# A change to a kernel

A Trainium2 kernel in raw Bass. Each change is traced through the code before it is run; then its result is given, and at the end why.

## The inputs

From the reference program:

~~~python
kernel_name = 'mk_decoder_preln_d2_seqx_r4_160f4c'
~~~

The reference program's inputs, by name, type and shape:

~~~text
x: float32 [8, 256, 256]
ctx_768: float32 [8, 256, 192]
mask_BxS2_bk0: bool [8, 256]
L0_attn_in_proj_w: float32 [1024, 256]
L0_attn_conv_w: float32 [512, 4]
L0_attn_conv_b: float32 [512]
L0_attn_x_proj_w: float32 [96, 512]
L0_attn_dt_proj_w: float32 [512, 64]
L0_attn_dt_proj_b: float32 [512]
L0_attn_A_log: float32 [512, 16]
L0_attn_D: float32 [512]
L0_attn_conv_w_b: float32 [512, 4]
L0_attn_conv_b_b: float32 [512]
L0_attn_x_proj_w_b: float32 [96, 512]
L0_attn_dt_proj_w_b: float32 [512, 64]
L0_attn_dt_proj_b_b: float32 [512]
L0_attn_A_b_log: float32 [512, 16]
L0_attn_D_b: float32 [512]
L0_attn_out_proj_w: float32 [256, 512]
L0_xattn_ln1_g: float32 [256]
L0_xattn_ln1_b: float32 [256]
L0_xattn_ln2_g: float32 [192]
L0_xattn_ln2_b: float32 [192]
L0_xattn_Wq: float32 [256, 256]
L0_xattn_bq: float32 [256]
L0_xattn_Wk: float32 [192, 256]
L0_xattn_bk: float32 [256]
L0_xattn_Wv: float32 [192, 256]
L0_xattn_bv: float32 [256]
L0_xattn_Wo: float32 [256, 256]
L0_xattn_bo: float32 [256]
L0_ffn_weight: float32 [256, 256]
L1_attn_W_DQ: float32 [256, 32]
L1_attn_b_DQ: float32 [32]
L1_attn_W_UQ: float32 [32, 1024]
L1_attn_b_UQ: float32 [1024]
L1_attn_W_DKV: float32 [256, 32]
L1_attn_b_DKV: float32 [32]
L1_attn_W_UK: float32 [32, 1024]
L1_attn_b_UK: float32 [1024]
L1_attn_W_UV: float32 [32, 1024]
L1_attn_b_UV: float32 [1024]
L1_attn_W_QR: float32 [32, 256]
L1_attn_b_QR: float32 [256]
L1_attn_W_KR: float32 [256, 32]
L1_attn_b_KR: float32 [32]
L1_attn_W_O: float32 [1024, 256]
L1_attn_b_O: float32 [256]
L1_xattn_ln_x_g: float32 [192]
L1_xattn_ln_x_b: float32 [192]
L1_xattn_ln_l_g: float32 [256]
L1_xattn_ln_l_b: float32 [256]
L1_xattn_qn_g: float32 [64]
L1_xattn_kn_g: float32 [64]
L1_xattn_Wq: float32 [256, 256]
L1_xattn_Wkv: float32 [512, 192]
L1_xattn_Wlkv: float32 [512, 256]
L1_xattn_Wo: float32 [256, 256]
L1_xattn_bo: float32 [256]
L1_ffn_U1: float32 [256, 64]
L1_ffn_V1: float32 [64, 1024]
L1_ffn_b1: float32 [1024]
L1_ffn_U2: float32 [1024, 64]
L1_ffn_V2: float32 [64, 256]
L1_ffn_b2: float32 [256]
~~~

## The kernel

This version passes the check below. Parts that the changes do not touch are left out, as marked.

~~~python
from contextlib import ExitStack
import concourse.bass as bass
from concourse import mybir
F32 = mybir.dt.float32
U8 = mybir.dt.uint8
ALU = mybir.AluOpType
ACT = mybir.ActivationFunctionType
AX_X = mybir.AxisListType.X
P = 128
NBATCH, SEQ, DM = 8, 256, 256
TILES = NBATCH * SEQ // P
EPS = 1e-5
DIN, NSTATE, TAPS, RANK = 512, 16, 4, 64
CH = DIN // P
HALVES = 2
HB = NBATCH // HALVES
HT = HB * SEQ
HTILES = HT // P
# ... lines 19 to 43 left out
def mamba_block(nc, dram, x_sb, ident, shared, load_next):
    with ExitStack() as ctx:
        def sb(name, shape, dt=F32):
            return ctx.enter_context(nc.sbuf_tensor(name, shape, dt))
        def sem(name):
            return ctx.enter_context(nc.semaphore(name))
        own = carve(shared, MAMBA_SHARED)
        in_w = own["in_w"]
        xp_w = own["xp_w"]
        dt_w = own["dt_w"]
        out_w = sb("out_w", [P, CH, DM])
        cols = sb("cols", [P, 2, NCOLS])
        a_neg = sb("a_neg", [P, 2, CH * NSTATE])
# ... lines 57 to 69 stand in the diff
        gate = sb("gate", [P, CH, HT])
        xc_fwd = sb("xc_fwd", [P, CH, HT])
        xc_tail = own["xc_tail"]
        xc = [[xc_fwd[:, c, :] for c in range(CH)],
              [xc_tail[:, 0, :], xc_tail[:, 1, :], norm_t[:, 0, :], norm_t[:, 1, :]]]
        delta = work
        gated = work
        du = sb("du", [P, CH, HT])
        xdbl = own["xdbl"]
        bc = sb("bc", [P, 2, 2, HT])
        decay = sb("decay", [P, 2, HT])
        inject = sb("inject", [P, 2, HT])
        state = sb("state", [P, 2, HT])
        readout = sb("readout", [P, 2, HT])
        inject_of = [inject[:, 0, :], inject[:, 1, :], xc_fwd[:, 0, :], xc_fwd[:, 1, :]]
        h_of = [state[:, 0, :], state[:, 1, :], xc_fwd[:, 2, :], xc_fwd[:, 3, :]]
        soft_ln = [inject[:, 0, :], inject[:, 1, :], state[:, 0, :], state[:, 1, :]]
        soft_w = [readout[:, 0, :], readout[:, 1, :], decay[:, 0, :], decay[:, 1, :]]
        psum = ctx.enter_context(nc.psum_tensor("mamba_psum", [P, CH, 2 * BANK], F32))
        bc_dram = nc.dram_tensor("bc_rows", [2, 2 * NSTATE, HT], F32, kind="Internal").ap()
        names = """x_loaded ident_loaded cols_loaded in_w_loaded w_loaded pads_zero xdbl_zero consts_set a_exped a_ready diag_ready stats_done mean_ready
            vareps_ready rstd_ready norm_ready tr_ready norm_t_ready inproj_ready xpad_read gate_read
# ... lines 92 to 98 stand in the diff
        banks = psum[:, :, :].rearrange("p c n -> p (c n)")
        block = ctx.enter_context(nc.Block())
        def direction(hf, d):
            return hf * 2 + d
        Y_ADDS = NSTATE * CH + 2
        STRIPS = 4
        SCANS = STRIPS + NSTATE * CH
        def by_batch(ap):
            return ap.rearrange("p (b l) -> p b l", b=HB)
        @block.sync
        def _(sp):
            x_tiles = dram["x"].rearrange("(t p) d -> p t d", p=P)
            sp.dma_start(cols[:, :, :], dram["mamba_cols"]).then_inc(s["cols_loaded"], 16)
            sp.dma_start(ident[:, :], dram["ident"]).then_inc(s["ident_loaded"], 16)
            for hf in range(HALVES):
                lo, hi = hf * HTILES, (hf + 1) * HTILES
                sp.dma_start(x_sb[:, lo:hi, :], x_tiles[:, lo:hi, :]).then_inc(s["x_loaded"], 16)
            sp.dma_start(in_w[:, :, :], dram["in_w"].rearrange("(c p) n -> p c n", p=P)).then_inc(s["in_w_loaded"], 16)
            sp.dma_start(xp_w[:, :, :, :], dram["xp_w"].rearrange("d (c p) n -> p d c n", p=P)).then_inc(s["w_loaded"], 16)
            sp.dma_start(dt_w[:, :, :], dram["dt_w"].rearrange("d p n -> p d n")).then_inc(s["w_loaded"], 16)
            sp.dma_start(out_w[:, :, :], dram["out_w"].rearrange("(c p) n -> p c n", p=P)).then_inc(s["w_loaded"], 16)
            def load_row(kind, slot, d, n):
                rows = bc_dram[d].rearrange("(k n) t -> n k t", k=2)[:, kind:kind + 1, :]
                src = (rows[n:n + 1] if isinstance(n, int) else rows[bass.ds(n, 1)]).partition_broadcast(P)
                sp.dma_start(bc[:, slot, kind:kind + 1, :], src.rearrange("p a k t -> p (a k) t")).then_inc(bc_loaded[kind][slot], 16)
            with sp.Fori(0, HALVES) as hf:
                for d in range(2):
                    sp.wait_ge(s["xdbl_ready"], direction(hf, d) * 2 + 2)
                    sp.dma_start(bc_dram[d], xdbl[RANK:XD, d, :]).then_inc(s["bc_stored"], 16)
                    sp.wait_ge(s["bc_stored"], direction(hf, d) * 16 + 16)
                    for k in range(2):
                        if d:
                            sp.wait_ge(s["inject_ready"], direction(hf, d) * (NSTATE * CH) - (1 - k) * CH)
                        load_row(0, k, d, k)
                    for k in range(2):
                        if d:
                            sp.wait_ge(s["readout_ready"], direction(hf, d) * (NSTATE * CH) - (1 - k) * CH)
                        load_row(1, k, d, k)
                    with sp.Fori(0, NSTATE // 2 - 1) as j:
                        for k in range(2):
                            used = direction(hf, d) * (NSTATE * CH) + j * (2 * CH) + (k + 1) * CH
                            sp.wait_ge(s["inject_ready"], used)
                            load_row(0, k, d, j * 2 + (2 + k))
                            sp.wait_ge(s["readout_ready"], used)
                            load_row(1, k, d, j * 2 + (2 + k))
            sp.wait_ge(s["readout_ready"], HALVES * 2 * NSTATE * CH - 2 * CH)
            load_next(sp)
        @block.gpsimd
        def _(pool):
            pool.memset(pow_c[:, 0, :], EPS).then_inc(s["consts_set"], 1)
# ... lines 149 to 160 stand in the diff
                        pool.wait_ge(s["sp_corr"], dirs * CH + c + 1)
                        pool.tensor_tensor(delta[:, c, :], delta[:, c, :], soft_w[c], ALU.subtract).then_inc(s["sp_diff_pool"], 1)
                    pool.wait_ge(s["delta_ready"], dirs * CH + 1)
                    pool.wait_ge(s["y_added"], dirs * Y_ADDS + 1)
                    pool.tensor_tensor(du[:, 0, :], delta[:, 0, :], xc[d][0], ALU.mult).then_inc(s["du_pool"], 1)
                    with pool.Fori(0, NSTATE // 2) as j:
                        for k in range(2):
                            pool.wait_ge(bc_loaded[0][k], dirs * (8 * NSTATE) + j * 16 + 16)
                            for c in range(CH):
                                if k == 0:
                                    if c == 0:
                                        pool.wait_ge(s["du_pool"], dirs + 1)
                                    else:
                                        pool.wait_ge(s["du_dve"], dirs * (CH - 1) + c)
# ... lines 175 to 180 stand in the diff
            act.activation(a_exp[:, :, :], cols[:, :, C_ALOG:NCOLS], ACT.Exp).then_inc(s["a_exped"], 1)
            with act.Fori(0, HALVES) as hf:
                def conv_first(d, c):
                    at = PAD * 2 if d else 0
                    act.activation(by_batch(xc[d][c]), xpad[:, c, :, at:at + SEQ],
                                   ACT.Identity, bias=cols[:, d, C_CONVB + c:C_CONVB + c + 1],
                                   scale=cols[:, d, C_CONVW + TAPS * c:C_CONVW + TAPS * c + 1]).then_inc(s["conv_first"], 1)
                def conv_silu(d, c):
                    act.wait_ge(s["conv_sum_ready"], direction(hf, d) * CH + c + 1)
                    act.activation(xc[d][c], xc[d][c], ACT.Silu).then_inc(s["xc_ready"], 1)
                def gate_silu(c):
                    act.wait_ge(s["inproj_ready"], hf * (2 * CH) + CH + c + 1)
                    act.activation(gate[:, c, :], sums[c], ACT.Silu).then_inc(s["gate_read"], 1)
                def save_xdbl(d):
                    for b in range(2):
                        act.wait_ge(s["xproj_ready"], direction(hf, d) * 2 + b + 1)
                        src = sums[CH - 1 if d else 0][0:XD, b * BANK:(b + 1) * BANK]
                        act.activation(xdbl[0:XD, d, b * BANK:(b + 1) * BANK], src, ACT.Copy).then_inc(s["xdbl_ready"], 1)
                act.wait_ge(s["tr_ready"], hf * 2 + 2)
                act.activation(norm_t[:, 1, :], sums[1], ACT.Copy).then_inc(s["norm_t_ready"], 1)
                act.wait_ge(s["pads_zero"], 2)
                for c in range(CH):
                    act.wait_ge(s["inproj_ready"], hf * (2 * CH) + c + 1)
                    act.activation(xpad_mid[:, c, :, :], by_batch(sums[c]), ACT.Copy).then_inc(s["xpad_read"], 1)
# ... lines 205 to 222 left out
                for d in range(2):
                    dirs = direction(hf, d)
                    if d:
                        for c in range(0, CH, 2):
                            act.wait_ge(s["y_added"], dirs * Y_ADDS - (CH - 1 - c))
                            act.activation(xpad_mid[:, c, :, :], by_batch(sums[c]), ACT.Copy).then_inc(s["y_saved_act"], 1)
                    def relu_abs(c):
                        act.wait_ge(s["dtproj_ready"], dirs * CH + c + 1)
                        bias = cols[:, d, C_DTB + c:C_DTB + c + 1]
                        act.activation(delta[:, c, :], sums[c], ACT.Relu, bias=bias).then_inc(s["sp_relu"], 1)
                        if d:
                            act.wait_ge(s["readout_ready"], dirs * (NSTATE * CH))
                        act.activation(soft_ln[c], sums[c], ACT.Abs, bias=bias).then_inc(s["sp_abs"], 1)
                    def exponential(c):
                        act.wait_ge(s["sp_abs"], dirs * CH + c + 1)
                        act.activation(du[:, c, :], soft_ln[c], ACT.Exp, scale=-1.0).then_inc(s["sp_exp"], 1)
# ... lines 239 to 246 left out
                    for c in range(CH):
                        act.wait_ge(s["sp_exp"], dirs * CH + c + 1)
                        act.activation(soft_ln[c], du[:, c, :], ACT.Ln, bias=1.0).then_inc(s["sp_ln"], 1)
                    if d == 0:
                        save_xdbl(1)
                    act.wait_ge(s["a_ready"], 1)
                    lo, hi = (1, SEQ) if d == 0 else (0, SEQ - 1)
                    with act.Fori(0, NSTATE // 2) as j:
                        for k in range(2):
                            for c in range(CH):
                                step = k * CH + c
                                if k == 0:
                                    act.wait_ge(s["delta_ready"], dirs * CH + c + 1)
# ... lines 260 to 265 stand in the diff
            with pe.Fori(0, HALVES) as hf:
                def x_proj(d):
                    for b in range(2):
                        for c in range(CH):
                            last = pe.matmul(sums[CH - 1 if d else 0][0:XD, b * BANK:(b + 1) * BANK], xp_w[:, d, c, :],
                                             xc[d][c][:, b * BANK:(b + 1) * BANK], start=c == 0, stop=c == CH - 1)
                        last.then_inc(s["xproj_ready"], 1)
                for c in range(2):
                    for t in range(HTILES):
                        pe.wait_ge(s["norm_ready"], hf * HTILES + t + 1)
                        last = pe.transpose(sums[c][:, t * P:(t + 1) * P], normed[:, t, c * P:(c + 1) * P], ident[:, :])
                    last.then_inc(s["tr_ready"], 1)
                pe.wait_ge(s["in_w_loaded"], 16)
                pe.wait_ge(s["norm_t_ready"], hf * 2 + 2)
                for m in range(2 * CH):
                    if m >= CH:
                        pe.wait_ge(s["xpad_read"], hf * CH + m - CH + 1)
                    for b in range(2):
                        for c in range(2):
                            last = pe.matmul(sums[m % CH][:, b * BANK:(b + 1) * BANK], in_w[:, c, m * P:(m + 1) * P],
                                             norm_t[:, c, b * BANK:(b + 1) * BANK], start=c == 0, stop=c == 1)
                    last.then_inc(s["inproj_ready"], 1)
                pe.wait_ge(s["xdbl_zero"], 1)
                pe.wait_ge(s["xc_ready"], direction(hf, 0) * CH + CH)
                pe.wait_ge(s["gate_read"], hf * CH + 1)
                pe.wait_ge(s["w_loaded"], 48)
                x_proj(0)
                for d in range(2):
                    dirs = direction(hf, d)
                    for c in range(CH):
# ... lines 296 to 302 left out
                        for b in range(2):
                            last = pe.matmul(sums[c][:, b * BANK:(b + 1) * BANK], dt_w[:, d, c * P:(c + 1) * P],
                                             xdbl[:, d, b * BANK:(b + 1) * BANK], start=True, stop=True)
                        last.then_inc(s["dtproj_ready"], 1)
                    pe.wait_ge(s["diag_ready"], 2 * CH)
                    for c in range(CH):
# ... lines 309 to 314 left out
                        for b in range(2):
                            cut = slice(b * BANK, (b + 1) * BANK)
                            last = pe.matmul(sums[c][:, cut], d_diag[:, d, c, :], xc[d][c][:, cut],
                                             start=True, stop=False, skip_group_check=True)
                            if d:
                                y_fwd = xpad_mid[:, c, b * HB // 2:(b + 1) * HB // 2, :]
                                last = pe.matmul(sums[c][:, cut], ident[:, :], y_fwd, start=False, stop=False, skip_group_check=True)
                        if c >= 2:
                            last.then_inc(s["y_added"], 1)
                    with pe.Fori(0, NSTATE // 2) as j:
                        for k in range(2):
                            for c in range(CH):
                                pe.wait_ge(s["readout_ready"], dirs * (NSTATE * CH) + j * (2 * CH) + k * CH + c + 1)
                                for b in range(2):
# ... lines 329 to 342 stand in the diff
            dve.wait_ge(s["cols_loaded"], 16)
            dve.wait_ge(s["ident_loaded"], 16)
            dve.wait_ge(s["a_exped"], 1)
            dve.tensor_scalar(a_neg[:, :, :], a_exp[:, :, :], -1.0, None, ALU.mult).then_inc(s["a_ready"], 1)
            for d in range(2):
# ... lines 348 to 365 stand in the diff
                    dirs = direction(hf, d)
                    for c in range(CH):
                        dve.wait_ge(s["conv_first"], dirs * CH + c + 1)
                        acc = by_batch(xc[d][c])
                        for k in range(1, TAPS):
                            at = PAD * 2 - k if d else k
                            if k > 1:
                                dve.wait_ge(s["conv_step"], dirs * (CH * 2) + c * 2 + k - 1)
                            w = cols[:, d, C_CONVW + TAPS * c + k:C_CONVW + TAPS * c + k + 1]
                            step = dve.scalar_tensor_tensor(out=acc, in0=xpad[:, c, :, at:at + SEQ], scalar=w, in1=acc,
                                                            op0=ALU.mult, op1=ALU.add)
                            step.then_inc(s["conv_sum_ready"] if k == TAPS - 1 else s["conv_step"], 1)
                for d in range(2):
                    dirs = direction(hf, d)
                    if d:
                        for c in range(1, CH, 2):
                            dve.wait_ge(s["y_added"], dirs * Y_ADDS - (CH - 1 - c))
                            dve.tensor_copy(xpad_mid[:, c, :, :], by_batch(sums[c])).then_inc(s["y_saved_dve"], 1)
                    for c in range(CH):
                        dve.wait_ge(s["sp_exp"], dirs * CH + c + 1)
                        dve.tensor_scalar(soft_w[c], du[:, c, :], 1.0, None, ALU.add).then_inc(s["sp_w"], 1)
                        dve.wait_ge(s["sp_w"], dirs * CH + c + 1)
                        dve.scalar_tensor_tensor(out=soft_w[c], in0=soft_w[c], scalar=1.0,
                                                 in1=du[:, c, :], op0=ALU.subtract, op1=ALU.subtract).then_inc(s["sp_corr"], 1)
                        if c % 2:
                            dve.wait_ge(s["sp_corr"], dirs * CH + c + 1)
                            dve.tensor_tensor(delta[:, c, :], delta[:, c, :], soft_w[c], ALU.subtract).then_inc(s["sp_diff_dve"], 1)
# ... lines 393 to 398 left out
                    for c in range(CH):
                        dve.wait_ge(s["sp_diff_dve" if c % 2 else "sp_diff_pool"], dirs * (CH // 2) + c // 2 + 1)
                        dve.wait_ge(s["sp_ln"], dirs * CH + c + 1)
                        dve.tensor_tensor(delta[:, c, :], delta[:, c, :], soft_ln[c], ALU.add).then_inc(s["delta_ready"], 1)
                        if c:
                            dve.wait_ge(s["delta_ready"], dirs * CH + c + 1)
                            dve.tensor_tensor(du[:, c, :], delta[:, c, :], xc[d][c], ALU.mult).then_inc(s["du_dve"], 1)
                    with dve.Fori(0, NSTATE // 2) as j:
                        def scan(step):
# ... lines 408 to 411 left out
                            way = slice(None, None, -1) if d else slice(None)
                            dve.tensor_tensor_scan(h[:, way], decay[:, slot, :][:, way], inject_of[step % CH][:, way],
                                                   0.0, ALU.mult, ALU.add).then_inc(s["strip_and_scan"], 1)
                        def read_out(step):
# ... lines 416 to 419 left out
                            dve.tensor_tensor(readout[:, step % 2, :], h_of[step % CH], bc[:, step // CH, 1, :],
                                              ALU.mult).then_inc(s["readout_ready"], 1)
                        scan(0)
                        for step in range(1, 2 * CH):
                            scan(step)
                            read_out(step - 1)
                        read_out(2 * CH - 1)
                for c in range(CH):
# ... lines 428 to 439 stand in the diff
DC = 192
CK = (P, DC - P)
E0 = 256
NH, DK, LAT, ROPE = 8, 128, 32, 32
KEYW = LAT + ROPE + 1
H4, DH = 4, 64
FF, LR = 1024, 64
FLT_MAX = 3.4028234663852886e38
# ... lines 448 to 469 left out
PER = {
# ... lines 471 to 473 left out
    "stats": 20, "moments": 20, "var": 5, "rstd": 5, "normed": 20, "turned": 10, "turned_act": 5, "turned_dve": 5,
# ... lines 475 to 490 left out
def load_layers(sp, dram, shared, mask_u8, s_in, s_ctx):
    w = carve(shared, WEIGHTS)
    def load(dst, src):
        sp.dma_start(dst, src).then_inc(s_in, 16)
# ... lines 495 to 497 left out
    sp.dma_start(w["ctx"][:, :, :], ctx_rows[:, 0:PT_, :]).then_inc(s_ctx, 16)
# ... lines 499 to 521 left out
def layers_block(nc, dram, x_sb, ident, shared, mask_u8, s_in, s_ctx):
    with ExitStack() as ctx:
        def sb(name, shape, dt=F32):
            return ctx.enter_context(nc.sbuf_tensor(name, shape, dt))
# ... lines 526 to 534 left out
        wq0, wk0, wv0, wo0, wf, w_dq, w_kv, uq_t, uk_t, uv_t, w_o, fold_q = (
            w[n] for n in "wq0 wk0 wv0 wo0 wf w_dq w_kv uq_t uk_t uv_t w_o fold_q".split())
        wq1, wkv1, wlkv1, wo1, u1, v1w, u2, v2w, cols, rows, ctx_sb = (
            w[n] for n in "wq1 wkv1 wlkv1 wo1 u1 v1w u2 v2w cols rows ctx".split())
# ... lines 539 to 565 left out
        stats = sb("lstats", [P, 2, PT_, 6])
# ... lines 567 to 569 left out
        prider = sb("prider", [P, 1])
        half_c = sb("half_c", [P, 4 * PT_])
        rstd = sb("lrstd", [P, 2, PT_])
# ... lines 573 to 611 left out
        def _(sp):
            ctx_rows = dram["ctx"].rearrange("(t p) d -> p t d", p=P)
            out_rows = dram["out"].rearrange("(t p) d -> p t d", p=P)
            def store(it):
                sp.wait_ge(s["x_added"], it * PER["x_added"] + PER["x_added"])
                sp.dma_start(out_rows[:, bass.ds(it * PT_, PT_), :], x_sb[:, bass.ds(it * PT_, PT_), :]).then_inc(s_out, 16)
            with sp.Fori(0, PAIRS - 1) as it:
                sp.wait_ge(s["c_normed"], it * PER["c_normed"] + PT_)
                sp.dma_start(ctx_sb[:, :, :], ctx_rows[:, bass.ds(it * PT_ + PT_, PT_), :]).then_inc(s["c_loaded"], 16)
                store(it)
            store(PAIRS - 1)
            sp.wait_ge(s_out, 16 * PAIRS)
        @block.gpsimd
        def _(pool):
            pool.memset(half_c[:, :], -0.5).then_inc(s_const, 1)
            pool.memset(ones[:, :], 1.0).then_inc(s_const, 1)
            pool.memset(prider[:, :], 0.0).then_inc(s_const, 1)
            pool.wait_ge(s_const, 3)
            def context_norm(j):
                pool.wait_ge(s["c_var"], j * PER["c_var"] + 1)
                pool.tensor_tensor(c_rstd[:, :], c_var[:, :], half_c[:, 0:PT_], ALU.pow).then_inc(s["c_rstd"], 1)
            def context_keys(j):
                pool.wait_ge(s["c_ms"], j * PER["c_ms"] + 1)
                pool.tensor_tensor(c_rms[:, :], c_ms[:, :], half_c[:, :], ALU.pow).then_inc(s["c_rms"], 1)
# ... lines 636 to 638 left out
                pool.tensor_tensor(k, k, c_rms[:, :].unsqueeze(2).broadcast_to([P, 4 * PT_, DH]), ALU.mult).then_inc(s["k1c_normed"], 1)
            def pair(it, more):
                def after(name, k):
                    pool.wait_ge(s[name], it * PER[name] + k)
                def inverse_root(n):
                    after("var", n + 1)
                    pool.tensor_tensor(rstd[:, n % 2, :], var[:, n % 2, :], half_c[:, 0:PT_], ALU.pow).then_inc(s["rstd"], 1)
                def rms_root(k):
                    after("ms", k + 1)
                    pool.tensor_tensor(rms[:, k, :], ms[:, k, :], half_c[:, :], ALU.pow).then_inc(s["rms"], 1)
                def add_bias(n, bias):
                    after("normed", 4 * n + 4)
                    pool.tensor_tensor(prider[:, :], prider[:, :], prider[:, :], ALU.mult)
                    xr = x_sb[:, bass.ds(it * PT_, PT_), :]
                    pool.tensor_tensor(xr, xr, bias.unsqueeze(1).broadcast_to([P, PT_, DM]), ALU.add).then_inc(s["x_biased"], 1)
# ... lines 654 to 678 left out
        def _(act):
# ... lines 680 to 682 left out
            def context_turned(j):
                for dst, g, b, name in ((c0_t, "ln2_g", "ln2_b", "c0_saved"), (c1_t, "lnx_g", "lnx_b", "c1_saved")):
                    for c in range(2):
                        act.wait_ge(s["c_turned"], j * PER["c_turned"] + c + 1)
                        act.activation(dst[0:CK[c], c, :], D[0][0:CK[c], c * BANK:(c + 1) * BANK], ACT.Identity,
# ... lines 688 to 692 left out
            def context_v0(j):
                act.wait_ge(s["v0_mm"], j * PER["v0_mm"] + 1)
                act.activation(v0[:, :, :].rearrange("p t d -> p (t d)"), D[3][:, :], ACT.Copy).then_inc(s["v0_saved"], 1)
            def context_k1(j):
                act.wait_ge(s["k1c_mm"], j * PER["k1c_mm"] + 1)
                act.activation(k1c[:, :, :].rearrange("p t d -> p (t d)"), D[1][:, :], ACT.Copy).then_inc(s["k1c_saved"], 1)
                act.activation(c_sq[:, :], D[1][:, :], ACT.Square).then_inc(s["c_sq"], 1)
            def context_k1_turned(j):
                for c in range(2):
                    act.wait_ge(s["k1c_turned"], j * PER["k1c_turned"] + c + 1)
                    act.activation(k1_t[:, c, :, 0:SEQ], D[1][:, c * BANK:(c + 1) * BANK].rearrange("p (b k) -> p b k", b=2),
                                   ACT.Copy).then_inc(s["k1c_placed"], 1)
            def context_v1(j):
                act.wait_ge(s["v1c_mm"], j * PER["v1c_mm"] + 1)
                act.activation(v1[:, :, 0:2, :], D[3][:, :].rearrange("p (b k n) -> p b k n", b=2, k=2), ACT.Copy).then_inc(s["v1c_saved"], 1)
            def pair(it, more):
                def after(name, k):
                    act.wait_ge(s[name], it * PER[name] + k)
                def turned(n, g=None, b=None):
                    after("turned", 2 * n + 1)
                    if g is None:
                        act.activation(x_t[:, 0, :], TB[:, 0:BANK], ACT.Copy).then_inc(s["turned_act"], 1)
                    else:
                        act.activation(x_t[:, 0, :], TB[:, 0:BANK], ACT.Identity, scale=col(g), bias=col(b)).then_inc(s["turned_act"], 1)
                def exps(quad, sp, n, keys):
# ... lines 718 to 720 left out
                    for r in range(n):
                        act.activation(pe_[:, quad % 2, r * keys:(r + 1) * keys], sp[:, r * keys:(r + 1) * keys], ACT.Exp,
# ... lines 723 to 731 left out
                act.activation(p_t[:, 0, 0:BANK], TB[:, 0:BANK], ACT.Copy).then_inc(s["p0_act"], 1)
                after("ctx0_mm", 1)
                act.activation(o_t[:, 0, :], D[1][:, 0:BANK], ACT.Copy).then_inc(s["ctx0_act"], 1)
# ... lines 735 to 743 left out
                def head_saved(n):
                    after("head_mm", n + 1)
                    act.activation(qh[0:KEYW, n % 4, :], head_bank(n)[0:KEYW, :], ACT.Copy, scale=sc_mla).then_inc(s["head_saved"], 1)
                def quad_turned(quad):
# ... lines 748 to 750 left out
                    act.activation(p_t[:, quad % 2, 0:BANK], TB[:, 0:BANK], ACT.Copy).then_inc(s["pt_act"], 1)
                def o_saved(k):
                    after("pv_mm", k * QUADS + QUADS // 2)
                    act.activation(o_t[:, 0, :], OB[0], ACT.Copy).then_inc(s["o_act"], 1)
# ... lines 755 to 774 left out
                act.activation(v1[:, :, 2:4, :], D[3][:, :].rearrange("p (b k n) -> p b k n", b=2, k=2), ACT.Copy).then_inc(s["v1l_saved"], 1)
                after("q1_turned", 1)
                for odd in range(2):
                    lo = odd * DH
                    act.activation(q1_z[odd][lo:lo + DH, 0, :], TB[lo:lo + DH, 0:BANK], ACT.Copy,
                                   scale=gamma[lo:lo + DH, 0:1]).then_inc(s["q1_act"], 1)
                after("k1l_turned", 1)
                act.activation(k1_t[:, 0, :, SEQ:2 * SEQ], D[3][:, 0:BANK].rearrange("p (b k) -> p b k", b=2), ACT.Copy).then_inc(s["k1l_act"], 1)
# ... lines 783 to 794 left out
                act.activation(p5_t[0:LR, :], D[1][0:LR, 0:BANK], ACT.Copy).then_inc(s["p5_saved"], 1)
                for m in range(FF // P):
                    after("h_mm", m + 1)
                    act.activation(h_sb[:, m, :], [D[0], D[3]][m % 4 // 2][:, m % 2 * BANK:(m % 2 + 1) * BANK],
                                   ACT.Gelu_apprx_tanh, bias=col("b1", m)).then_inc(s["gelu"], 1)
                after("qt_mm", 1)
                act.activation(qt5[0:LR, :], D[1][0:LR, BANK:2 * BANK], ACT.Copy).then_inc(s["qt_saved"], 1)
                if more:
                    context_v1(it + 1)
            context_turned(0)
# ... lines 805 to 812 stand in the diff
            pair(PAIRS - 1, False)
        @block.tensor
        def _(pe):
            pe.wait_ge(s_in, loaded)
            for h in range(NH):
                at = BANK + h * (LAT + 1)
                pe.matmul(D[3][0:LAT + 1, at:at + LAT + 1], uq_t[:, h, :], uk_t[:, h, :], start=True, stop=True)
            for h in range(NH):
                at = h % 4 * LAT
# ... lines 822 to 824 left out
            def rows_times(dst, src_t, w, name, lo=0, n=DM, by_bank=False):
                for t in range(PT_):
                    for c in range(2):
                        last = pe.matmul(dst[:, t * n:(t + 1) * n], src_t[:, c, t * P:(t + 1) * P],
                                         w[:, c, lo:lo + n], start=c == 0, stop=c == 1)
                    if t == PT_ - 1 or (by_bank and t == 1):
                        last.then_inc(s[name], 1)
            def cols_times(dst, w, src_t, name):
                for e in range(2):
                    for c in range(2):
                        last = pe.matmul(dst[:, e * BANK:(e + 1) * BANK], w[:, c, e * P:(e + 1) * P],
                                         src_t[:, c, :], start=c == 0, stop=c == 1)
                    last.then_inc(s[name], 1)
            def turn_rows(dst, src, name, width=DM):
                for c in range(2):
                    w = min(P, width - c * P)
                    for t in range(PT_):
                        last = pe.transpose(dst[0:w, c * BANK + t * P:c * BANK + (t + 1) * P], src[:, t, c * P:c * P + w], ident[:, :])
# ... lines 843 to 859 left out
            def context_v1(j):
                wait("v0_saved", j, 1)
                rows_times(D[3], c1_t, wkv1, "v1c_mm", lo=DM)
            def pair(it, more):
                def after(name, k):
                    wait(name, it, k)
                def turn(n):
                    for c in range(2):
                        for t in range(PT_):
                            if c == 0:
                                after("normed", 4 * n + t + 1)
# ... lines 871 to 999 left out
                rows_times(D[3], x_t, wlkv1, "v1l_mm", lo=DM)
# ... lines 1001 to 1062 left out
                if more:
                    context_v1(it + 1)
            context_turn(0)
            pe.wait_ge(s_set, 2)
            for h in range(NH):
                pe.matmul(D[2][:, 0:DM], buv_rep[:, h, :], w_o[:, h, :], start=h == 0, stop=h == NH - 1)
            for c in range(2):
                pe.matmul(D[2][:, BANK:BANK + DM], bv_rep[:, c, :], wo0[:, c, :], start=c == 0, stop=c == 1)
            pe.wait_ge(s_abs, 1)
            pe.matmul(D[3][:, 0:1], ones[:, :], scales[:, 0:1], start=True, stop=True).then_inc(s_fold, 1)
            pe.wait_ge(s_set, SETUP)
# ... lines 1074 to 1081 stand in the diff
        @block.vector
        def _(dve):
            def context_norm(j):
                def after(name, k):
                    dve.wait_ge(s[name], j * PER[name] + k)
                after("c_loaded", 16)
                for t in range(PT_):
                    dve.bn_stats(c_stats[:, t, :], ctx_sb[:, t, :]).then_inc(s["c_stats"], 1)
                after("c_stats", 4)
                dve.memset(rider[:, 0:1], 0.0)
                for t in range(PT_):
                    dve.bn_aggr(c_moments[:, t, :], c_stats[:, t, :]).then_inc(s["c_moments"], 1)
                after("c_moments", 4)
                dve.tensor_scalar(c_var[:, :], c_moments[:, :, 1], EPS, None, ALU.add).then_inc(s["c_var"], 1)
            def context_scale(j):
                dve.wait_ge(s["c_rstd"], j * PER["c_rstd"] + 1)
                for t in range(PT_):
                    dve.tensor_scalar(c_nrm[:, t, :], ctx_sb[:, t, :], c_moments[:, t, 0:1], c_rstd[:, t:t + 1],
                                      ALU.subtract, ALU.mult).then_inc(s["c_normed"], 1)
            def context_squares(j):
                dve.wait_ge(s["c_sq"], j * PER["c_sq"] + 1)
                dve.tensor_reduce(c_ss[:, :], c_sq[:, :].rearrange("p (a d) -> p a d", d=DH), AX_X, ALU.add).then_inc(s["c_ss"], 1)
                dve.wait_ge(s["c_ss"], j * PER["c_ss"] + 1)
                dve.tensor_scalar(c_ms[:, :], c_ss[:, :], 1.0 / DH, 1e-16, ALU.mult, ALU.max).then_inc(s["c_ms"], 1)
            def pair(it, more):
                def after(name, k):
                    dve.wait_ge(s[name], it * PER[name] + k)
                def tile_of(t, n=1):
                    return x_sb[:, bass.ds(it * PT_ + t, n), :]
                def statistics(n, t):
                    dve.bn_stats(stats[:, n % 2, t, :], tile_of(t).rearrange("p a d -> p (a d)")).then_inc(s["stats"], 1)
                def layernorm(n, twice=False):
                    after("stats", 4 * n + 4)
                    dve.memset(rider[:, 1:2], 0.0)
                    for t in range(PT_):
                        dve.bn_aggr(moments[:, n % 2, t, :], stats[:, n % 2, t, :]).then_inc(s["moments"], 1)
                    after("moments", 4 * n + 4)
                    dve.tensor_scalar(var[:, n % 2, :], moments[:, n % 2, :, 1], 1.0 + EPS if twice else 1.0,
                                      EPS * EPS if twice else EPS, ALU.mult, ALU.add).then_inc(s["var"], 1)
                    after("rstd", n + 1)
                    if n >= 2:
                        after("turned", 2 * (n - 1))
                    for t in range(PT_):
                        dve.tensor_scalar(nrm[:, n % 2, t, :], tile_of(t).rearrange("p a d -> p (a d)"), moments[:, n % 2, t, 0:1],
                                          rstd[:, n % 2, t:t + 1], ALU.subtract, ALU.mult).then_inc(s["normed"], 1)
                def turned(n, g=None, b=None):
# ... lines 1128 to 1131 left out
                    else:
                        dve.tensor_scalar(x_t[:, 1, :], src, col(g, 1), col(b, 1), ALU.mult, ALU.add).then_inc(s["turned_dve"], 1)
                def mean_square(k):
                    after("sq", k + 1)
                    dve.tensor_reduce(ss[:, k, :], sq[:, k, :].rearrange("p (a d) -> p a d", d=DH), AX_X, ALU.add).then_inc(s["ss"], 1)
                    after("ss", k + 1)
                    dve.tensor_scalar(ms[:, k, :], ss[:, k, :], 1.0 / DH, 1e-16, ALU.mult, ALU.max).then_inc(s["ms"], 1)
                def rms_norm(k, src, name):
                    after("rms", k + 1)
                    dve.tensor_tensor(qk_n[:, k, :, :].rearrange("p t (h d) -> p (t h) d", d=DH), src.rearrange("p (a d) -> p a d", d=DH),
                                      rms[:, k, :].unsqueeze(2).broadcast_to([P, 4 * PT_, DH]), ALU.mult).then_inc(s[name], 1)
                def add_to_x(src, name, k, done, n=None):
                    for half in range(2):
                        after(name, k + half + 1)
                        dve.tensor_tensor(tile_of(2 * half, 2), src[:, half * BANK:(half + 1) * BANK].rearrange("p (t d) -> p t d", d=DM),
                                          tile_of(2 * half, 2), ALU.add).then_inc(s["x_added"], 1)
                        if n is not None:
                            after("x_added", done + half + 1)
                            dve.memset(rider[:, 0:1], 0.0)
                            for t in range(2 * half, 2 * half + 2):
# ... lines 1152 to 1158 left out
                dve.tensor_scalar(q0_t[:, 1, :], D[3][:, BANK:2 * BANK], sc_attn0, bqs[:, 1:2], ALU.mult, ALU.add).then_inc(s["q0_dve"], 1)
# ... lines 1160 to 1173 left out
                for half in range(2):
                    after("out0_mm", half + 1)
                    for t in range(2 * half, 2 * half + 2):
                        x_tile = tile_of(t).rearrange("p a d -> p (a d)")
                        dve.scalar_tensor_tensor(out=x_tile, in0=D[3][:, t * DM:(t + 1) * DM], scalar=rinv[:, 0, t:t + 1],
                                                 in1=x_tile, op0=ALU.mult, op1=ALU.add).then_inc(s["x_added"], 1)
                    after("x_added", 2 * half + 2)
                    dve.memset(rider[:, 0:1], 0.0)
                    for t in range(2 * half, 2 * half + 2):
# ... lines 1183 to 1189 left out
                dve.tensor_scalar(kk[0:LAT + ROPE, :], D[1][0:LAT + ROPE, BANK:2 * BANK], col("bkv", 0, LAT + ROPE), None, ALU.add).then_inc(s["kk_saved"], 1)
                after("ckvn_mm", 1)
                dve.tensor_tensor(ckvn[:, :, :], D[0][:, 0:PT_ * LAT].rearrange("p (t d) -> p t d", d=LAT),
                                  row("bdkv", LAT).unsqueeze(1).broadcast_to([P, PT_, LAT]), ALU.add).then_inc(s["ckvn_saved"], 1)
                def quad_max(quad, sp, n, batch=None):
                    after("scored", quad + 1)
                    if batch is not None:
                        keys = sp[:, :].rearrange("p (c k) -> p c k", c=2)[:, :, 0:SEQ]
                        m = mask[:, bass.ds(it * 2 + batch, 1), :].broadcast_to([P, 2, SEQ])
                        dve.tensor_tensor(keys, keys, m, ALU.add).then_inc(s["masked"], 1)
                        after("masked", quad - QUADS + 1)
                    dve.tensor_reduce(negm[:, quad % 2, 0:n], sp[:, :].rearrange("p (r k) -> p r k", r=n), AX_X, ALU.max,
                                      negate=True).then_inc(s["maxed"], 1)
                def quad_norm(quad, n, keys):
# ... lines 1204 to 1206 left out
                    for r in range(n):
                        p_row = pe_[:, quad % 2, r * keys:(r + 1) * keys]
                        dve.tensor_scalar(p_row, p_row, rinv[:, quad % 2, r:r + 1], None, ALU.mult).then_inc(s["p_normed"], 1)
# ... lines 1210 to 1236 left out
                for odd in range(2):
                    lo = odd * DH
                    dve.tensor_scalar(q1_z[odd][lo:lo + DH, 1, :], TB[lo:lo + DH, BANK:2 * BANK], gamma[lo:lo + DH, 0:1], None,
                                      ALU.mult).then_inc(s["q1_dve"], 1)
# ... lines 1241 to 1263 left out
            for h in range(NH):
                last = dve.tensor_scalar(buv_rep[:, h, :], ones[:, :], col("buv", h), None, ALU.mult)
            last.then_inc(s_set, 1)
            for c in range(2):
                last = dve.tensor_scalar(bv_rep[:, c, :], ones[:, :], col("bv", c), None, ALU.mult)
            last.then_inc(s_set, 1)
            context_scale(0)
            dve.tensor_scalar(mask[:, :, :], mask_u8[:, :, :], 1.0, FLT_MAX, ALU.subtract, ALU.mult).then_inc(s_set, 1)
            dve.tensor_scalar(bqs[:, :], cols[:, COLS["bq"][0]:COLS["bq"][0] + 2], sc_attn0, None, ALU.mult).then_inc(s_set, 1)
            dve.scalar_tensor_tensor(out=gamma[:, :], in0=col("qn"), scalar=sc_attn1, in1=col("kn"),
                                     op0=ALU.mult, op1=ALU.mult).then_inc(s_set, 1)
# ... lines 1275 to 1279 left out
            dve.tensor_tensor(row("bo"), D[2][:, 0:DM], row("bo"), ALU.add).then_inc(s_set, 1)
            dve.tensor_tensor(row("bo0"), D[2][:, BANK:BANK + DM], row("bo0"), ALU.add).then_inc(s_set, 1)
            dve.tensor_scalar(scales[:, 1:2], D[3][:, 0:1], 1.0 / (DM * DM), EPS, ALU.mult, ALU.max).then_inc(s_set, 1)
            dve.wait_ge(s_set, 11)
            dve.tensor_scalar(scales[:, 2:3], scales[:, 1:2], 0.5, None, ALU.mult).then_inc(s_set, 1)
            dve.tensor_scalar(scales[:, 3:4], scales[:, 1:2], -0.5, None, ALU.mult).then_inc(s_set, 1)
            dve.wait_ge(s_set, 13)
            flat = wf[:, :, :].rearrange("p c n -> p (c n)")
            dve.tensor_scalar(tern[:, 1, :], flat, scales[:, 2:3], scales[:, 1:2], ALU.is_gt, ALU.mult).then_inc(s_set, 1)
            dve.tensor_scalar(tern[:, 2, :], flat, scales[:, 3:4], scales[:, 1:2], ALU.is_lt, ALU.mult).then_inc(s_set, 1)
            dve.wait_ge(s_set, 15)
            dve.tensor_tensor(flat, tern[:, 1, :], tern[:, 2, :], ALU.subtract).then_inc(s_set, 1)
# ... lines 1292 to 1298 left out
def layout(a):
# ... lines 1300 to 1325 left out
    out = {
# ... lines 1327 to 1332 left out
        "out_w": f[m + "out_proj_w"].T,
# ... lines 1334 to 1349 left out
def decoder_kernel(nc, dram):
    with ExitStack() as ctx:
        x_sb = ctx.enter_context(nc.sbuf_tensor("x_sb", [P, TILES, DM], F32))
# ... lines 1353 to 1357 left out
        mamba_block(nc, dram, x_sb, ident, shared, lambda sp: load_layers(sp, dram, shared, mask_u8, s_in, s_ctx))
        layers_block(nc, dram, x_sb, ident, shared, mask_u8, s_in, s_ctx)
def kernel(**inputs):
# ... lines 1361 to 1365 left out
    for name, v in layout(inputs).items():
        arrays[f"{name}_dram"] = v
        dram[name] = nc.dram_tensor(f"{name}_dram", v.shape, mybir.dt.from_np(v.dtype), kind="ExternalInput").ap()
    dram["out"] = nc.dram_tensor("out_dram", (NBATCH * SEQ, DM), F32, kind="ExternalOutput").ap()
# ... lines 1370 to 1372 left out
~~~

## The check

Each version is built for the chip and then run in the instruction-level simulator with its race detector on. The run must end, and the outputs must be finite and agree with the reference within bounds. A version can fail by a data race, a semaphore race, a deadlock, NaN or inf, wrong values, a read of memory that it has not written, or a refusal by the build. The simulator fills memory that was never written with NaN and refuses most reads of bytes that still belong to an earlier tile.

## Change 1, to the kernel above

~~~diff
--- before.py
+++ after.py
@@ -57,13 +57,14 @@
         a_exp = sb("a_exp", [P, 2, CH * NSTATE])
         d_diag = sb("d_diag", [P, 2, CH, P])
         pow_c = sb("pow_c", [P, 2, HTILES])
-        stats = sb("stats", [P, HTILES, 6])
-        meanvar = sb("meanvar", [P, HTILES, 2])
+        stats = sb("stats", [P, TILES, 6])
+        meanvar = sb("meanvar", [P, TILES, 2])
         rider = sb("rider", [P, 1])
-        vareps = sb("vareps", [P, HTILES])
-        rstd = sb("rstd", [P, HTILES])
+        prider = sb("mamba_prider", [P, 1])
+        vareps = sb("vareps", [P, TILES])
+        rstd = sb("rstd", [P, TILES])
         work = sb("work", [P, CH, HT])
-        normed = work[:, 0:2, :].rearrange("p a (t d) -> p (a t) d", d=DM)
+        normed = sb("normed", [P, HTILES, DM])
         norm_t = own["norm_t"]
         xpad = own["xpad"]
         xpad_mid = xpad[:, :, :, PAD:PAD + SEQ]
@@ -92,7 +93,7 @@
             conv_first conv_step conv_sum_ready xc_ready xproj_ready xdbl_ready bc_stored b_even b_odd c_even c_odd
             dtproj_ready sp_relu sp_abs sp_exp sp_w sp_corr sp_diff_pool sp_diff_dve sp_ln delta_ready du_pool du_dve
             strip_and_scan decay_ready inject_ready readout_ready y_added y_saved_act y_saved_dve gated_ready
-            outproj_ready x_updated""".split()
+            outproj_ready out_read x_updated""".split()
         s = {n: sem(n) for n in names}
         bc_loaded = [[s["b_even"], s["b_odd"]], [s["c_even"], s["c_odd"]]]
         sums = [psum[:, c, :] for c in range(CH)]
@@ -149,12 +150,15 @@
             pool.memset(pow_c[:, 1, :], -0.5).then_inc(s["consts_set"], 1)
             pool.memset(xpad[:, :, :, 0:PAD], 0.0).then_inc(s["pads_zero"], 1)
             pool.memset(xpad[:, :, :, PAD + SEQ:ROW], 0.0).then_inc(s["pads_zero"], 1)
-            pool.wait_ge(s["consts_set"], 2)
+            pool.memset(prider[:, :], 0.0).then_inc(s["consts_set"], 1)
+            pool.wait_ge(s["consts_set"], 3)
+            for hf in range(HALVES):
+                half = slice(hf * HTILES, (hf + 1) * HTILES)
+                pool.wait_ge(s["mean_ready"], (hf + 1) * HTILES)
+                pool.tensor_tensor(vareps[:, half], meanvar[:, half, 1], pow_c[:, 0, :], ALU.add).then_inc(s["vareps_ready"], 1)
+                pool.wait_ge(s["vareps_ready"], hf + 1)
+                pool.tensor_tensor(rstd[:, half], vareps[:, half], pow_c[:, 1, :], ALU.pow).then_inc(s["rstd_ready"], 1)
             with pool.Fori(0, HALVES) as hf:
-                pool.wait_ge(s["mean_ready"], hf * HTILES + HTILES)
-                pool.tensor_tensor(vareps[:, :], meanvar[:, :, 1], pow_c[:, 0, :], ALU.add).then_inc(s["vareps_ready"], 1)
-                pool.wait_ge(s["vareps_ready"], hf + 1)
-                pool.tensor_tensor(rstd[:, :], vareps[:, :], pow_c[:, 1, :], ALU.pow).then_inc(s["rstd_ready"], 1)
                 for d in range(2):
                     dirs = direction(hf, d)
                     for c in range(0, CH, 2):
@@ -175,6 +179,12 @@
                                 step = k * CH + c
                                 pool.wait_ge(s["strip_and_scan"], dirs * SCANS + j * (2 * CH) + step + 1)
                                 pool.tensor_tensor(inject_of[c], du[:, c, :], bc[:, k, 0, :], ALU.mult).then_inc(s["inject_ready"], 1)
+                for g in range(2):
+                    pool.wait_ge(s["out_read"], hf * 2 + g + 1)
+                    pool.tensor_tensor(prider[:, :], prider[:, :], prider[:, :], ALU.mult).then_inc(s["consts_set"], 1)
+                    x_rows = x_sb[:, bass.ds(hf * HTILES + 4 * g, 4), :]
+                    pool.tensor_tensor(x_rows, du[:, g, :].rearrange("p (t d) -> p t d", d=DM),
+                                       x_rows, ALU.add).then_inc(s["x_updated"], 1)
         @block.scalar
         def _(act):
             act.wait_ge(s["cols_loaded"], 16)
@@ -260,6 +270,10 @@
                                 act.wait_ge(s["strip_and_scan"], dirs * SCANS + j * (2 * CH) + step + 3)
                                 act.activation(by_batch(decay[:, c % 2, :])[:, :, lo:hi], by_batch(delta[:, c, :])[:, :, lo:hi],
                                                ACT.Exp, scale=a_neg[:, d, bass.ds(j * 2 + (c * NSTATE + k), 1)]).then_inc(s["decay_ready"], 1)
+                for g in range(2):
+                    act.wait_ge(s["outproj_ready"], hf * 2 + g + 1)
+                    act.activation(du[:, g, :], sums[2 + g], ACT.Copy).then_inc(s["out_read"], 1)
+                act.wait_ge(s["x_updated"], hf * 2 + 2)
         @block.tensor
         def _(pe):
             pe.wait_ge(s["ident_loaded"], 16)
@@ -329,14 +343,13 @@
                                     last = pe.matmul(sums[c][:, b * BANK:(b + 1) * BANK], ident[:, :],
                                                      readout[:, c % 2, b * BANK:(b + 1) * BANK], start=False, stop=False, skip_group_check=True)
                                 last.then_inc(s["y_added"], 1)
-                pe.wait_ge(s["gated_ready"], hf * CH + 2)
-                for g in range(HTILES // 4):
-                    pe.wait_ge(s["gated_ready"], hf * CH + CH)
-                    for t in range(4 * g, 4 * g + 4):
-                        dst = banks[:, t * DM:(t + 1) * DM]
-                        for c in range(CH):
-                            last = pe.matmul(dst, gated[:, c, t * P:(t + 1) * P], out_w[:, c, :], start=c == 0, stop=c == CH - 1)
-                    last.then_inc(s["outproj_ready"], 1)
+                pe.wait_ge(s["gated_ready"], hf * CH + CH)
+                for t in range(HTILES):
+                    dst = sums[2 + t // 4][:, t % 4 * DM:(t % 4 + 1) * DM]
+                    for c in range(CH):
+                        last = pe.matmul(dst, gated[:, c, t * P:(t + 1) * P], out_w[:, c, :], start=c == 0, stop=c == CH - 1)
+                    if t % 4 == 3:
+                        last.then_inc(s["outproj_ready"], 1)
         @block.vector
         def _(dve):
             dve.memset(xdbl[XD:P, :, :], 0.0).then_inc(s["xdbl_zero"], 1)
@@ -348,18 +361,21 @@
                 for c in range(CH):
                     dve.tensor_scalar(d_diag[:, d, c, :], ident[:, :], cols[:, d, C_D + c:C_D + c + 1], None,
                                       ALU.mult).then_inc(s["diag_ready"], 1)
-            dve.wait_ge(s["x_loaded"], 16 * HALVES)
+            for hf in range(HALVES):
+                dve.wait_ge(s["x_loaded"], 16 * hf + 16)
+                for t in range(hf * HTILES, (hf + 1) * HTILES):
+                    dve.bn_stats(stats[:, t, :], x_sb[:, t, :]).then_inc(s["stats_done"], 1)
+                dve.wait_ge(s["stats_done"], (hf + 1) * HTILES)
+                for t in range(hf * HTILES, (hf + 1) * HTILES):
+                    dve.bn_aggr(meanvar[:, t, :], stats[:, t, :]).then_inc(s["mean_ready"], 1)
             with dve.Fori(0, HALVES) as hf:
-                for t in range(HTILES):
-                    dve.bn_stats(stats[:, t, :], x_sb[:, bass.ds(hf * HTILES + t, 1), :].rearrange("p a d -> p (a d)")).then_inc(s["stats_done"], 1)
-                dve.wait_ge(s["stats_done"], hf * HTILES + HTILES)
+                dve.wait_ge(s["rstd_ready"], hf + 1)
                 dve.memset(rider[:, :], 0.0)
                 for t in range(HTILES):
-                    dve.bn_aggr(meanvar[:, t, :], stats[:, t, :]).then_inc(s["mean_ready"], 1)
-                dve.wait_ge(s["rstd_ready"], hf + 1)
-                for t in range(HTILES):
-                    dve.tensor_scalar(normed[:, t, :], x_sb[:, bass.ds(hf * HTILES + t, 1), :].rearrange("p a d -> p (a d)"),
-                                      meanvar[:, t, 0:1], rstd[:, t:t + 1], ALU.subtract, ALU.mult).then_inc(s["norm_ready"], 1)
+                    tile = hf * HTILES + t
+                    dve.tensor_scalar(normed[:, t, :], x_sb[:, bass.ds(tile, 1), :].rearrange("p a d -> p (a d)"),
+                                      meanvar[:, bass.ds(tile, 1), 0], rstd[:, bass.ds(tile, 1)],
+                                      ALU.subtract, ALU.mult).then_inc(s["norm_ready"], 1)
                 dve.wait_ge(s["tr_ready"], hf * 2 + 1)
                 dve.tensor_copy(norm_t[:, 0, :], sums[0]).then_inc(s["norm_t_ready"], 1)
                 for d in range(2):
@@ -428,12 +444,6 @@
                     dve.wait_ge(s["y_added"], hf * (2 * Y_ADDS) + 2 * Y_ADDS - (CH - 1 - c))
                     dve.scalar_tensor_tensor(out=gated[:, c, :], in0=sums[c], scalar=0.5, in1=gate[:, c, :],
                                              op0=ALU.mult, op1=ALU.mult).then_inc(s["gated_ready"], 1)
-                for g in range(HTILES // 4):
-                    dve.wait_ge(s["outproj_ready"], hf * (HTILES // 4) + g + 1)
-                    x_rows = x_sb[:, bass.ds(hf * HTILES + 4 * g, 4), :]
-                    dve.tensor_tensor(x_rows, banks[:, g * 4 * DM:(g + 1) * 4 * DM].rearrange("p (t d) -> p t d", d=DM),
-                                      x_rows, ALU.add).then_inc(s["x_updated"], 1)
-                dve.wait_ge(s["x_updated"], hf * (HTILES // 4) + HTILES // 4)
 SETUP = 18
 PAIRS = NBATCH // 2
 PT_, PTOK = 2 * SEQ // P, 2 * SEQ
@@ -805,8 +815,8 @@
             context_k0(0)
             context_v0(0)
             context_k1(0)
+            context_v1(0)
             context_k1_turned(0)
-            context_v1(0)
             act.wait_ge(s_set, SETUP)
             with act.Fori(0, PAIRS - 1) as it:
                 pair(it, True)
@@ -1074,8 +1084,8 @@
             context_k0(0)
             context_v0(0)
             context_k1(0)
+            context_v1(0)
             context_k1_turn(0)
-            context_v1(0)
             with pe.Fori(0, PAIRS - 1) as it:
                 pair(it, True)
             pair(PAIRS - 1, False)
~~~

### Trace

1. Diff, in order:
   - Buffers: `stats`, `meanvar`, `vareps` and `rstd` grow from 8 to 16 tiles. `normed` becomes its own [P, 8, 256] buffer of 8192 bytes per partition. `mamba_prider` is new.
   - Semaphores: `out_read` is added.
   - Pool: a third `consts_set` increment, and variance and root for both halves before the loop. A tail per half adds `du` to `x_sb` and increments `x_updated`.
   - ACT: a tail copies `sums[2 + g]` to `du[:, g, :]`, then waits on `x_updated`.
   - PE: the output projection goes to `sums[2]` and `sums[3]` (banks 4 to 7), after all gated channels.
   - DVE: statistics are hoisted before the loop under a wait on `x_loaded` at `16 * hf + 16`. Normalisation indexes `meanvar` and `rstd` by register. The `x_sb` addition goes away.
   - Second block: `context_v1(0)` comes before the k1 turn on both ACT and PE.

2. Space. `normed` costs 8192 bytes, the statistics tens of floats. The sizes of `shared` and several tensors lie in omitted lines, so the total cannot be formed.

3. `normed` apart from `work`. DVE writes it at half 0, and PE transposes it for c = 0 and 1. At half 1 DVE rewrites it only after `y_added` waits of half 0, which stand behind those transposes in PE order. PE may still read `gated` (in `work`) for the output projection of half 0; `normed` no longer overlaps it. ACT's Relu into `delta` at half 1 waits for `dtproj_ready`, later in PE order than the projection. Both accesses are ordered.

4. Pool statistics. `pow_c` and `prider` are written under `consts_set` 1, 2, 3 and `wait_ge(..., 3)` follows. For hf = 0, `mean_ready >= 8` means tiles 0 to 7, since only DVE increments it in order; for hf = 1, 16 means all. `vareps_ready` 1 and 2 precede the two `ALU.pow` operations. DVE waits `rstd_ready >= hf + 1`, which also covers its own `meanvar` writes. The scalar slices are [P, 1]; at hf = 1, t = 7 the index is 15, in range.

5. PE tail. For t = 0, `dst = sums[2][:, 0:256]`; t = 3 ends at column 1024 of `sums[2]` and increments to 1; t = 4 begins `sums[3]`; t = 7 increments to 2. Two tiles share one bank, but each group closes before the next begins, so the start flag of the second costs nothing. `gated_ready >= hf * 4 + 4` means DVE has read every `sums[c]`. ACT reads banks 4 and 5 while PE writes 6 and 7: no shared bank.

6. Does ACT overwrite `du` while Pool still reads it? `outproj_ready` follows gated, which follows every `y_added`, hence every readout, scan and injection. All injection reads are complete. `du[:, g, :]` holds 1024 floats, seen as 4 × 256, matching `x_rows`. Pool waits `out_read` at 1 and 2, then 3 and 4.

7. Next half against the tail. PE transposes into `sums[0]` and `sums[1]`, which nobody is reading. In-projection m = 2 writes `sums[2]`: it stands behind `norm_t_ready >= 4`, which needs ACT's second `norm_t` copy, and ACT reaches that only after `x_updated >= 2`. So both `out_read` copies are finished. The `du` writes of half 1 by ACT Exp stand behind the same wait. DVE reads `x_sb` tiles 8 to 15 while Pool updates 0 to 7: disjoint. There is no cycle, as ACT's wait on Pool depends only on ACT's earlier copies.

8. `prider` is multiplied in place again at each g. It stays in its own partitions, and the Trainium skill's GPSIMD reference places the hazard between cores reading partitions another core wrote. Each core here reads its own. The later `consts_set` increments come after the only printed wait on it, on the same engine.

9. The hoisted DVE wait. SP issues, back to back with no wait between them:
   `sp.dma_start(x_sb[:, lo:hi, :], x_tiles[:, lo:hi, :]).then_inc(s["x_loaded"], 16)` for hf = 0 and hf = 1. Both transfers are in flight and increment one semaphore. The old code waited `16 * HALVES` = 32, which only both complete transfers can reach. The new code waits `16 * hf + 16`: at hf = 0 that is 16.

10. Can 16 be reached other than by the first DMA in full? The Trainium skill's page "DMA: Bandwidth & Descriptors" says that each participating engine posts its own +1 as its share lands, and that two DMAs in flight on one semaphore can pass the wait for the first before it has fully landed. With 128 partitions, 16 engines take part in each. Example: 15 engines have finished DMA 0 and one of them has also finished its share of DMA 1; the value is 15 + 1 = 16. DVE starts `bn_stats(stats[:, 0, :], x_sb[:, 0, :])` while the sixteenth engine's partitions of tiles 0 to 7 are missing. Being on one issuing queue gives no completion order. Does another wait close it? DVE waited `cols_loaded`, `ident_loaded` and `a_exped` earlier; those cover other transfers issued before. Nothing orders the second x DMA after the first or separates their increments. The suspicion stands. At hf = 1 the value 32 is the full total and is sound.

11. Similar places in the printed code: `w_loaded` is waited only at 48, the total of three; `bc_stored` is waited for by SP right after each store; the row slots are gated by consumption before reissue; `c_loaded` is issued after the previous copy was consumed. The new wait at 16 is alone in using a partial total of concurrent transfers.

12. Second block order. PE: `context_k1`, `context_v1` (waiting `v0_saved` 1, writing `D[3]`), then the turn. ACT: k1 saved, v1 saved, then k1 turned. Both orders match, `v0_saved` comes from an earlier ACT step, and k1 turns in `D[1]`, apart from `D[3]`. No cycle is visible. The omitted lines of `context_k1_turn` decide the rest.

13. Weighing. Tail, PSUM and the half overlap are ordered. The wait for `x_loaded` at 16 can be met by increments of two different DMAs, a property of the program on every schedule for a detector that tracks who satisfies a wait. The consequent early read of `x_sb` is the data side of the same fault. The forecast is a semaphore race at the first hoisted wait.

Verdict before the run: it fails with a semaphore race (chance of passing: 7 in 100).

### Result

The version failed with a semaphore race.

~~~text
SemaphoreRace: DVE (I-1249) waits for semaphore $102 x_loaded >= 16, which can be met by SP (I-54) (incremented it to 16) and also by SP (I-55) (incremented it to 32): on hardware the wait may pass after either.
~~~

## Trying a fix

Steps 9 and 10 already found this fault. I-54 and I-55 are SP's two x transfers, both raising `x_loaded`; I-1249 is DVE's hoisted wait at 16. A repair can count each transfer apart. A separate semaphore per half keeps the early start that waiting for 32 would lose.

~~~diff
--- before.py
+++ after.py
@@ -94,5 +94,5 @@
             dtproj_ready sp_relu sp_abs sp_exp sp_w sp_corr sp_diff_pool sp_diff_dve sp_ln delta_ready du_pool du_dve
             strip_and_scan decay_ready inject_ready readout_ready y_added y_saved_act y_saved_dve gated_ready
-            outproj_ready out_read x_updated""".split()
+            outproj_ready out_read x_updated x_rest_loaded""".split()
         s = {n: sem(n) for n in names}
         bc_loaded = [[s["b_even"], s["b_odd"]], [s["c_even"], s["c_odd"]]]
@@ -114,5 +114,5 @@
             for hf in range(HALVES):
                 lo, hi = hf * HTILES, (hf + 1) * HTILES
-                sp.dma_start(x_sb[:, lo:hi, :], x_tiles[:, lo:hi, :]).then_inc(s["x_loaded"], 16)
+                sp.dma_start(x_sb[:, lo:hi, :], x_tiles[:, lo:hi, :]).then_inc(s["x_rest_loaded" if hf else "x_loaded"], 16)
             sp.dma_start(in_w[:, :, :], dram["in_w"].rearrange("(c p) n -> p c n", p=P)).then_inc(s["in_w_loaded"], 16)
             sp.dma_start(xp_w[:, :, :, :], dram["xp_w"].rearrange("d (c p) n -> p d c n", p=P)).then_inc(s["w_loaded"], 16)
@@ -363,5 +363,5 @@
                                       ALU.mult).then_inc(s["diag_ready"], 1)
             for hf in range(HALVES):
-                dve.wait_ge(s["x_loaded"], 16 * hf + 16)
+                dve.wait_ge(s["x_rest_loaded" if hf else "x_loaded"], 16)
                 for t in range(hf * HTILES, (hf + 1) * HTILES):
                     dve.bn_stats(stats[:, t, :], x_sb[:, t, :]).then_inc(s["stats_done"], 1)
~~~

Each x semaphore now receives 16 from exactly one transfer, so reaching 16 proves that this half has landed. Both loops are Python loops, so the name is chosen while the code is built. The patch costs one semaphore and no SBUF. A left-out wait on `x_loaded` at 32 would deadlock, and a fault in the tail or in the reordered `context_v1(0)` may have been hidden. The printed waits show neither, so passing is likely. Chance of passing: 85 in 100.

The patched version failed with a data race.

~~~text
RaceCondition: Single-core race (core 0)
READ(mamba_prider) without proper synchronization with prior op WRITE(mamba_prider) which is Pool instruction #149, but this READ is only synchronized with Pool instructions through #148.
Prior Instruction I-428 :  PL TensorTensor wait:S[out_read]>=R[Pool_tmp_339] out=[dt.float32@mamba_prider_set:[[1, 128], [1, 1]]] in=[dt.float32@mamba_prider_set:[[1, 128], [1, 1]], dt.float32@mamba_prider_set:[[1, 128], [1, 1]]] op=AluOpType.mult  update:S[consts_set]++1
Current Instruction I-441 :  PL TensorTensor wait:S[out_read]>=R[Pool_tmp_438] out=[dt.float32@mamba_prider_set:[[1, 128], [1, 1]]] in=[dt.float32@mamba_prider_set:[[1, 128], [1, 1]], dt.float32@mamba_prider_set:[[1, 128], [1, 1]]] op=AluOpType.mult  update:S[consts_set]++1
Prior Instruction Traceback:
  File
~~~

### A second try, on top of the first

The first fault is gone, and a second that it hid now shows. I-428 and I-441 are two Pool multiplications of `prider` in the new tail. Each reads what its predecessor wrote, but waits only on `out_read`. For g = 0 and g = 1 of one half, ACT can raise `out_read` without any result of Pool's first multiplication, so Pool instruction #149 stays uncovered: the message sees synchronisation only through #148. Step 8 considered which cores own the partitions, but not completion of the same engine's earlier write. The line set off by the change is `pool.tensor_tensor(prider[:, :], prider[:, :], prider[:, :], ALU.mult)`. It already increments `consts_set`: three memsets give 3, and each multiplication adds one. Waiting for `3 + hf * 2 + g` covers every predecessor, across the halves too.

~~~diff
--- before.py
+++ after.py
@@ -181,4 +181,5 @@
                                 pool.tensor_tensor(inject_of[c], du[:, c, :], bc[:, k, 0, :], ALU.mult).then_inc(s["inject_ready"], 1)
                 for g in range(2):
+                    pool.wait_ge(s["consts_set"], hf * 2 + (g + 3))
                     pool.wait_ge(s["out_read"], hf * 2 + g + 1)
                     pool.tensor_tensor(prider[:, :], prider[:, :], prider[:, :], ALU.mult).then_inc(s["consts_set"], 1)
~~~

The four waits ask for 3, 4, 5 and 6, each reached by operations already issued before it on Pool, so they cannot deadlock. Only Pool's printed lines raise `consts_set`, and later increments are ordered after each wait. The `x_sb` additions touch disjoint tiles and `du` is guarded by `out_read`. The remaining risk is another fault behind this one, perhaps in the second block's reordered `context_v1(0)`, whose neighbours are partly left out. Chance of passing: 85 in 100.

The patched version passed the check.

The run confirms separate counts for the two x transfers and an ordered `prider` (not run on a chip). Both races are cured, with the early start kept; the price is one semaphore and a completion wait between the tail's multiplications. The wait for 3 repeats the earlier `pool.wait_ge(s["consts_set"], 3)`. That only Pool raises `consts_set` is seen in the printed lines alone; for the left-out lines it rests on the run that passed. The first forecast's "The printed waits show neither" is false: the tail fault stood in printed lines.

## Why change 1 failed

Before the change, `dve.wait_ge(s["x_loaded"], 16 * HALVES)` protected these lines. The Trainium skill's "DMA: Bandwidth & Descriptors" gives the rule: each engine's share is counted on its own, so with transfers in flight together on one semaphore a partial total does not show which transfer has landed. A chip can therefore take statistics of stale bytes (not run).

The second race follows another rule of the check: issue order on Pool does not show that an earlier write is complete, so an operation that reads it needs a wait that covers that write or an explicit drain. Before the change the mamba block had no `prider`. The product there is zero times zero, and nothing printed uses it, so that race puts no output value at risk in the printed lines. The second patch gives the check the order that it asks for; in the printed lines it changes no output value.

The trace in hindsight. The forecast of a semaphore race was right, and steps 9 and 10 decided it. Step 8 missed the second fault: it asked which core owns the partitions and found that the multiplications stay in place, but not whether the earlier write had completed. Step 13's "Tail, PSUM and the half overlap are ordered" therefore went too far for `prider`.

Step 12 left its order open because the body of `context_k1_turn` is left out, and step 2 left the space open because sizes are not printed. The patched version keeps the larger buffers, the tail of `out_read` and `x_updated`, and the new `context_v1(0)` order, and it passed with them. That settles these doubts for the check; the chip was not run.

To carry over. When a change splits a wait for the full total of several DMAs into waits for partial totals, check whether the transfers can be in flight together on that one semaphore. If they can, a partial total does not show which transfer has landed. When it also adds an operation that reads its own earlier result, look for a wait that covers that earlier write, even on the same engine.
